# A change to a kernel

A Trainium2 kernel in raw Bass. Each change is traced through the code before it is run; then its result is given, and at the end why.

## The inputs

From the reference program:

~~~python
kernel_name = 'mk_early_fusion_d1_tok_img512_r4_4524a9'
~~~

The reference program's inputs, by name, type and shape:

~~~text
x: float32 [64, 3, 96, 96]
txt: float32 [64, 128, 128]
L0_tok_W_main: float32 [64, 768]
L0_tok_b_main: float32 [64]
L0_tok_W_sx: float32 [16, 768]
L0_tok_b_sx: float32 [16]
L0_tok_W_sy: float32 [16, 768]
L0_tok_b_sy: float32 [16]
L0_tok_ln_g: float32 [128]
L0_tok_ln_b: float32 [128]
L0_attn_Wqkv: float32 [384, 128]
L0_attn_bqkv: float32 [384]
L0_attn_Wproj: float32 [128, 128]
L0_attn_bproj: float32 [128]
L0_ffn_ln1_g: float32 [128]
L0_ffn_ln1_b: float32 [128]
L0_ffn_wq: float32 [128, 128]
L0_ffn_wk: float32 [128, 128]
L0_ffn_wv: float32 [128, 128]
L0_ffn_wo: float32 [128, 128]
L0_ffn_ln2_g: float32 [128]
L0_ffn_ln2_b: float32 [128]
L0_ffn_wr: float32 [128, 64]
L0_ffn_w1: float32 [64, 128, 512]
L0_ffn_b1: float32 [64, 512]
L0_ffn_w2: float32 [64, 512, 128]
L0_ffn_b2: float32 [64, 128]
~~~

## The kernel

This version passes the check below. Parts that the changes do not touch are left out, as marked.

~~~python
from contextlib import ExitStack
import concourse.bass as bass
from concourse import mybir
F32 = mybir.dt.float32
U32 = mybir.dt.uint32
BF16 = mybir.dt.bfloat16
ALU = mybir.AluOpType
ACT = mybir.ActivationFunctionType
AX = mybir.AxisListType
B = 64
NP = 6
IMG = 36
TXT = 128
N = IMG + TXT
H = 128
HALF = N // 2
NH = 8
HD = H // NH
E = 64
# ... lines 20 to 26 stand in the diff
EPS = 1e-5
# ... lines 28 to 35 stand in the diff
PARTS = ((0, SPLIT), (SPLIT, HALF))
def program(nc, x, txt, w_tok, b_tok, ln_g, ln_b, moves, ident_d, tri, rope, w_qk0, b_qk0, w_v0, b_v0,
            w_o0, w_qk1, one_row, w_v1, w_o1, g1, be1, g2, be2, w_r, w1, b1, w2, b2, out):
    with ExitStack() as ctx:
        def sb(name, shape, dt=F32):
            return ctx.enter_context(nc.sbuf_tensor(name, shape, dt))
# ... lines 42 to 48 stand in the diff
        ident = sb("ident", [128, 128])
        trif = sb("trif", [HALF, HALF])
        trib = sb("trib", [HALF, HALF], BF16)
        allb = sb("allb", [HALF, HALF], BF16)
        movem = sb("movem", [128, 4, 128])
        wtok = sb("wtok", [128, 6, 128])
        btok = sb("btok", [128, 1])
# ... lines 56 to 73 left out
        iota = sb("iota", [HALF, E])
        zeros = sb("zeros", [128, 2 * ROW])
        mhalf = sb("mhalf", [128, 8])
        b1c = sb("b1c", [128, E, FC])
        def two(name, shape, dt=F32):
            return [sb(f"{name}{p}", shape, dt) for p in range(2)]
# ... lines 80 to 85 left out
        x2 = two("x2", [HALF, 2, 2, ROW])
        ln = range(3)
# ... lines 88 to 93 left out
        rt = two("rt", [128, 8, N])
        qk = two("qk", [128, 4, N])
        qkb = two("qkb", [128, 4, N], BF16)
        keys = two("keys", [128, 4, 2, N])
        qm = two("qm", [128, 2, N])
        mx = two("mx", [HALF, 2, NH * 32])
# ... lines 100 to 106 stand in the diff
        oT = two("oT", [128, 2, N])
        lg = two("lg", [HALF, 2, E])
        v8 = two("v8", [HALF, 2, 8])
        i8 = two("i8", [HALF, 2, 8], U32)
        dif = two("dif", [HALF, 2])
        e2 = two("e2", [HALF, 2])
        ix = two("ix", [HALF, 2, 2])
        oh = two("oh", [HALF, 2, 2, E], BF16)
        ohs = two("ohs", [HALF, 2, E], BF16)
        before = two("before", [HALF, 2, E])
        taken = two("taken", [HALF, E])
        sel = two("sel", [HALF, 2, 2, E])
        pos = two("pos", [HALF, 2, 2])
        keep = two("keep", [HALF, 2, 2])
        mnp = two("mnp", [HALF, 2, 2])
        slf = two("slf", [HALF, 2, 2])
        scu = two("scu", [HALF, 2, 2], U32)
# ... lines 124 to 128 left out
        with ExitStack() as early:
# ... lines 130 to 135 left out
            gpad = sa("gpad", [128, GRP, 8, 8])
            tok = sa("tok", [2 * IMG, 8, H])
            tok2 = sa("tok2", [2 * IMG, 8, H])
            tstat = sa("tstat", [2 * IMG, 8, 6])
            tmv = sa("tmv", [2 * IMG, 8, 2])
# ... lines 141 to 157 stand in the diff
        tmpd = [f[:, 12 * H:16 * H].rearrange("p (t c) -> p t c", t=4) for f in flat]
        patch_consts_in = sem("patch_consts_in")
        consts_in = sem("consts_in")
        xs_in = [sem(f"xs_in{i}") for i in range(2)]
        memset_done = sem("memset_done")
        iota_done = sem("iota_done")
        tables_step = sem("tables_step")
        slots_zeroed = sem("slots_zeroed")
        choices_zeroed = sem("choices_zeroed")
        patch_rows = sem("patch_rows")
        patch_ps = sem("patch_ps")
        patch_sb = sem("patch_sb")
        emb_ps = sem("emb_ps")
        emb_sb = sem("emb_sb")
        tokT_ps = sem("tokT_ps")
        tokT_sb = sem("tokT_sb")
        tok_ps = sem("tok_ps")
# ... lines 175 to 189 stand in the diff
        xin_ready = sems("xin_ready")
        xh2_step = sems("xh2_step")
# ... lines 192 to 211 left out
        h_ready = sems("h_ready")
# ... lines 213 to 223 left out
        taken_ready = sem("taken_ready")
        cnt_read = sems("cnt_read")
        slot_step = sems("slot_step")
# ... lines 227 to 243 stand in the diff
        fin_out = [sem(f"fin_out{p}") for p in range(BUFS)]
        patch_consts = [
            (ident[:, :], ident_d), (movem[:, :, :], moves.rearrange("s p n -> p s n")),
            (wtok[:, :, :], w_tok.rearrange("(k p) n -> p k n", p=128)), (btok[:, :], b_tok),
            (lng[:, :], ln_g.broadcast_to([2 * IMG, H])), (lnb[:, :], ln_b.broadcast_to([2 * IMG, H])),
# ... lines 249 to 256 left out
        def c1(n):
            return n + 1
        def c2(n, a):
            return n * 2 + (a + 1)
# ... lines 261 to 264 left out
        def n2(it, p):
            return it * 2 + (p + 1)
        def settled(eng):
            eng.sem_inc(waits_passed, 1)
        R = [ps[:, 4 * p:4 * p + 4, :] for p in range(2)]
        def bank(p, b, rows, c0, c1):
            return ps[0:rows, 4 * p + b, c0:c1]
        def schedule(eng, half, tail):
            last = B // 2 - 1
# ... lines 274 to 284 left out
        def patch_order(eng, patches, tokens_of):
            last = B // GRP // 2 - 1
            patches(0, 0)
            with eng.Fori(0, last) as m:
                patches(m, 1)
                tokens_of(m, 0)
                patches(m + 1, 0)
                tokens_of(m, 1)
# ... lines 293 to 313 stand in the diff
        @block.sync
        def _(sp):
            for s in fin_out:
                sp.sem_inc(s, 32)
            for dst, src in patch_consts:
                sp.dma_start(dst, src).then_inc(patch_consts_in, 16)
# ... lines 320 to 326 left out
            for dst, src in consts:
                sp.dma_start(dst, src).then_inc(consts_in, 16)
            with sp.Fori(0, B // GRP // 2 - 1) as m:
                for i in range(2):
                    sp.wait_ge(patch_rows, n2(m, i) + 1)
                    load_patches(m + 1, i)
            def load_image(p, image):
                sp.dma_start(hin[p][0:IMG, 0, :], tokens[image, :, :].rearrange("o n c -> (o n) c")).then_inc(hin_in[p], 16)
# ... lines 335 to 338 left out
            sp.wait_ge(tok_out, 16 + 16)
            for p in range(2):
                load_image(p, bass.ds(p, 1))
            sp.wait_ge(tok_out, 16 * 4 + 16)
            with sp.Fori(0, B // 2 - 1) as n:
                for p in range(2):
# ... lines 345 to 384 stand in the diff
                    o = out.rearrange("b (t q) c -> q (b t) c", t=2)
                    for q0, q1 in PARTS:
                        sp.dma_start(o[q0:q1, bass.ds(it * 16 + 4 * p, 4), :], fin[p][q0:q1, :, :]).then_inc(fin_out[p], 16)
            for p in range(BUFS):
# ... lines 389 to 395 stand in the diff
                def turn_chunk(k):
                    if not (first(m) and i == 0):
                        pe.wait_ge(patch_sb, m * 12 + (6 * i + k))
                        pe.wait_ge(tok_sb, m * 2 + i)
                    elif k > 1:
                        pe.wait_ge(patch_sb, k)
# ... lines 402 to 404 left out
                    ins.then_inc(patch_ps, 1)
                pe.wait_ge(patch_rows, n2(m, i) + 1)
                turn_chunk(0)
                for k in range(6):
                    if k < 5:
                        turn_chunk(k + 1)
                    pe.wait_ge(patch_sb, m * 12 + (6 * i + k + 1) + 1)
# ... lines 412 to 526 left out
            def half(light, heavy, more=True):
                lp, la, lnum = light
                if heavy:
                    hp, ha, hn = heavy
# ... lines 531 to 585 left out
            def tail(n):
# ... lines 587 to 590 left out
                    logits(p, n)
                for p in range(2):
# ... lines 593 to 626 stand in the diff
                act.sem_inc(s, 1)
            act.wait_ge(memset_done, 1)
            act.wait_ge(patch_consts_in, 16 * len(patch_consts))
            with act.Fori(0, 2) as it:
                for i in range(2):
                    act.wait_ge(emb_ps, it * 2 + (i + 1) + 1)
                    act.wait_ge(tokT_ps, it * 2 + i + 1)
                    for j in range(NP):
                        ins = act.activation(gpad[:, :, 1:7, 1 + j],
# ... lines 636 to 648 stand in the diff
                act.activation(pT[p][:, s, 4 * half:4 * half + 4, :].rearrange("p (b g) n -> p b (g n)", b=2),
                               R[p][0:HALF, 2 * half:2 * half + 2, 0:2 * N], ACT.Exp, scale=SCALE).then_inc(exp_done[p], 1)
            def copy_turned(p, a, n):
                act.wait_ge(xT_ps[p], c2(n, a))
# ... lines 653 to 657 left out
            def copy_rows(p, n):
                act.wait_ge(x2T_ps[p], c1(n))
                act.activation(x2T[p][:, :], bank(p, 1, 128, 0, N), ACT.Identity).then_inc(x2T_ready[p], 1)
            def copy_logits(p, n):
                act.wait_ge(lg_ps[p], c1(n))
# ... lines 663 to 668 left out
            def half(light, heavy, more=True):
                lp, la, lnum = light
                if heavy:
                    hp, ha, hn = heavy
# ... lines 673 to 703 left out
                elif more:
                    act.wait_ge(qk_roped[lp], c1(lnum))
# ... lines 706 to 708 left out
                if heavy and ha == 0 and not first(hn):
                    copy_logits(hp, hn - 1)
                    act.wait_ge(idx_ready[hp], c1(hn - 1))
                    act.activation(e2[hp][:, :], dif[hp][:, :], ACT.Exp).then_inc(e2_ready[hp], 1)
            def tail(n):
# ... lines 714 to 716 left out
                    copy_logits(p, n)
                for p in range(2):
# ... lines 719 to 733 stand in the diff
                    act.wait_ge(fin_ready, it * BUFS + (p + 1))
                    for q0, q1 in PARTS:
                        act.dma_start(yl[p][q0:q1, :, :, :], y[q0:q1, bass.ds(it * 16 + 4 * p, 4)]).then_inc(yl_in[p], 16)
        @block.gpsimd
        def _(pool):
            pool.memset(mhalf[:, :], -0.5)
            pool.iota(iota[:, :], [[1, E]], base=0, channel_multiplier=0, allow_small_or_imprecise_dtypes=True
                      ).then_inc(iota_done, 1)
            pool.wait_ge(iota_done, 1)
            settled(pool)
            for n, s in enumerate([tok_out, *ey_out]):
                pool.dma_start(scratch[n:n + 1, :], iota[0:1, :]).then_inc(s, 16)
            with pool.Fori(0, 4) as it:
# ... lines 747 to 769 stand in the diff
                pool.wait_ge(ve_ready[l][p], count)
# ... lines 771 to 777 stand in the diff
                pool.wait_ge(ve_ready[1][p], n * 2 + 1)
                pool.tensor_tensor(rs[1][p][:, :, 1], ve[1][p][:, :, 1], mhalf[0:HALF, 0:2], ALU.pow
                                   ).then_inc(rs_ready[1][p], 1)
            def normalize(l, p, n, src, out, done):
                pool.wait_ge(rs_ready[l][p], n * 2 + 2 if l == 1 else c1(n))
                settled(pool)
# ... lines 784 to 786 left out
                ins.then_inc(done[p], 1)
            def expert_rows(p, n):
                pool.wait_ge(h_ready[p], c2(n, 1))
# ... lines 790 to 794 left out
                pool.tensor_tensor(xh2[p][:, :, :], xh2[p][:, :, :], g2r[:, None, :].broadcast_to([HALF, 2, H]),
                                   ALU.mult).then_inc(xh2_step[p], 1)
                if not first(n):
                    pool.wait_ge(scat_out[p], n * 64)
                    settled(pool)
                pool.tensor_scalar(x2[p][:, :, :, H], x2[p][:, :, :, H], float(4 * N), None, ALU.add)
                pool.wait_ge(xh2_step[p], n * 2 + 2)
                pool.tensor_tensor(x2[p][:, :, :, 0:H], xh2[p][:, :, None, :].broadcast_to([HALF, 2, 2, H]),
# ... lines 803 to 813 stand in the diff
                lp, la, lnum = light
                next_image = heavy and heavy[1] == 1 and not (isinstance(heavy[2], int) and heavy[2] == B // 2 - 1)
# ... lines 816 to 824 left out
                else:
                    if more:
                        pool.wait_ge(rope_step[lp], lnum * 3 + 3)
                        pool.tensor_tensor(qk[lp][:, :, :], rt[lp][:, 0:4, :], rt[lp][:, 4:8, :], ALU.add
                                           ).then_inc(qk_roped[lp], 1)
                    if not first(lnum):
# ... lines 831 to 840 stand in the diff
                deviations(0, p, 0)
# ... lines 842 to 860 stand in the diff
            dve.memset(allb[:, :], 1.0)
            dve.memset(taken[0][:, :], 0.0).then_inc(taken_ready, 1)
            for p in range(2):
                dve.memset(bank(p, 0, 128, 2 * N, 32 * BLOCKS), 1.0)
                dve.memset(keys[p][:, :, :, :], 0.0)
# ... lines 866 to 868 left out
            def gather_patches(m, i):
                dve.wait_ge(xs_in[i], m * (16 * GRP) + 16 * GRP)
                dve.wait_ge(patch_ps, m * 12 + 6 * i + 1)
# ... lines 872 to 874 left out
                ins.then_inc(patch_rows, 1)
            def patches(m, i):
                for k in range(6):
                    dve.wait_ge(patch_ps, m * 12 + (6 * i + k + 1) + 1)
                    if k < 2:
                        dve.wait_ge(emb_ps, m * 2 + i + 1)
                    b = 6 * (k % 2)
                    dve.tensor_copy(xT[k % 2][:, :, :], ps[:, b:b + 2, 0:288]).then_inc(patch_sb, 1)
            def tokens_of(m, i, more=True):
                dve.wait_ge(tok_ps, m * 2 + (i + 1) + 1)
                dve.wait_ge(tok_out, m * 32 + (16 * i + 16))
                dve.tensor_copy(tok[:, :, :].rearrange("p (g q) c -> p g (q c)", g=2), ps[0:2 * IMG, 6:8, :]
                                ).then_inc(tok_sb, 1)
                dve.wait_ge(tok_sb, m * 2 + (i + 1) + 1)
# ... lines 889 to 892 left out
                settled(dve)
                for q in range(8):
                    ins = dve.bn_aggr(tmv[:, q, :], tstat[:, q, :])
# ... lines 896 to 902 stand in the diff
                ins.then_inc(tok_norm, 1)
            gather_patches(0, 0)
            def first_patches(m, i):
                patches(m, i)
                if first(m) and i == 0:
# ... lines 908 to 910 left out
            dve.tensor_copy(trib[:, :], trif[:, :]).then_inc(tables_step, 1)
            for g in range(4):
                dve.tensor_scalar(ropeb[:, g, :], ropet[:, g, :], bqk0[:, g:g + 1], None, ALU.mult)
                dve.tensor_scalar(rt[0][:, g, :], ropet[:, 4 + g, :], bqk0[:, 4 + g:5 + g], onerow[:, 0:1] if g >= 2 else 0.0,
                                  ALU.mult, ALU.add).then_inc(tables_step, 1)
            dve.wait_ge(tables_step, 5)
            dve.tensor_tensor(ropeb[:, :, :], ropeb[:, :, :], rt[0][:, 0:4, :], ALU.add).then_inc(tables_step, 1)
            dve.wait_ge(iota_done, 1)
# ... lines 919 to 930 stand in the diff
                    ins = dve.tensor_scalar(out[p][:, t, :], src[p][:, t, :], mv[l][p][:, t, 0:1], rs[l][p][:, t, c:c + 1],
                                            ALU.subtract, ALU.mult)
                ins.then_inc(done[p], 1)
            def add_residual(p, a, n):
                dve.wait_ge(y_ps[p], c2(n, a))
                if a == 1:
                    dve.wait_ge(xin_ready[p], c1(n))
                    if not first(n):
                        dve.wait_ge(resid_ready[p], c1(n - 1))
                        dve.wait_ge(xh2_step[p], n * 2)
                dve.tensor_tensor((h1 if a == 0 else xm)[p][:, :, :],
                                  bank(p, 2, HALF, 0, 2 * H).rearrange("p (t c) -> p t c", t=2),
                                  (hin if a == 0 else xin)[p][:, :, :], ALU.add).then_inc(h_ready[p], 1)
                dve.wait_ge(h_ready[p], c2(n, a))
# ... lines 945 to 950 left out
            def top_two(p, n):
# ... lines 952 to 969 left out
                dve.tensor_tensor(ohs[p][:, :, :], oh[p][:, :, 0, :], oh[p][:, :, 1, :], ALU.add).then_inc(ohs_ready[p], 1)
            def read_counts(p, n):
                dve.wait_ge(cnt_ps[p], c1(n))
# ... lines 973 to 977 left out
                dve.wait_ge(cnt_read[p], c1(n))
                dve.sem_inc(taken_ready, 1)
            def find_slots(p, n):
                dve.tensor_tensor(sel[p][:, :, :, :], before[p][:, :, None, :].broadcast_to([HALF, 2, 2, E]),
                                  oh[p][:, :, :, :], ALU.mult).then_inc(slot_step[p], 1)
                dve.wait_ge(slot_step[p], n * 7 + 1)
                dve.tensor_reduce(pos[p][:, :, :], sel[p][:, :, :, :], AX.X, ALU.add).then_inc(slot_step[p], 1)
                dve.wait_ge(slot_step[p], n * 7 + 2)
# ... lines 986 to 992 stand in the diff
                    dve.wait_ge(scat_out[p], n * 64)
                dve.tensor_tensor(scu[p][:, :, :], slf[p][:, :, :], off[p][:, :, :], ALU.add).then_inc(scu_ready[p], 1)
                dve.wait_ge(e2_ready[p], c1(n))
                dve.tensor_scalar(gt[p][:, :, 1], e2[p][:, :], 1.0, None, ALU.add).then_inc(slot_step[p], 1)
# ... lines 997 to 999 left out
                dve.tensor_tensor(gt[p][:, :, 1], gt[p][:, :, 0], e2[p][:, :], ALU.mult).then_inc(slot_step[p], 1)
                dve.wait_ge(slot_step[p], n * 7 + 7)
                dve.tensor_tensor(gate[:, bass.ds(n * 8 + 4 * p, 4)], gt[p][:, :, :].rearrange("p t k -> p (t k)"),
                                  keep[p][:, :, :].rearrange("p t k -> p (t k)"), ALU.mult).then_inc(gate_done[p], 1)
            def denominators(p, a, n):
                dve.wait_ge(o_ps[p], c2(n, a))
# ... lines 1006 to 1088 left out
                dve.wait_ge(hin_in[p], 48)
                statistics(0, p, 0, hin)
# ... lines 1091 to 1123 stand in the diff
                for p in range(BUFS):
                    dve.wait_ge(yl_in[p], it * 32 + 32)
                    dve.wait_ge(fin_out[p], it * 32 + 32)
                    for t in range(4):
                        ins = dve.scalar_tensor_tensor(tmpd[p][:, t, :], yl[p][:, t, 0, :],
                                                       gate[:, bass.ds(it * 32 + (8 * p + 2 * t), 1)],
                                                       resid[:, bass.ds(it * 16 + (4 * p + t), 1), :].rearrange("p o c -> p (o c)"),
                                                       ALU.mult, ALU.add)
                    ins.then_inc(fin_step, 1)
                    dve.wait_ge(fin_step, it * BUFS + (p + 1))
# ... lines 1134 to 1160 left out
    before = np.triu(np.ones((HALF, HALF), np.float32), 1)
# ... lines 1162 to 1188 left out
    one = np.zeros((128, 1), np.float32)
# ... lines 1190 to 1212 left out
~~~

## The check

Each version is built for the chip and then run in the instruction-level simulator with its race detector on. The run must end, and the outputs must be finite and agree with the reference within bounds. A version can fail by a data race, a semaphore race, a deadlock, NaN or inf, wrong values, a read of memory that it has not written, or a refusal by the build. The simulator fills memory that was never written with NaN and refuses most reads of bytes that still belong to an earlier tile. The race detector takes semaphore waits and drains, with what follows from them, as order. Queue order serves between TensorE's matmuls and transposes, except in the row-tile case below; on another engine it does not order a compute instruction's write after an earlier compute instruction's read, whatever the distance. It also counts as data races, when nothing orders them, two engines on one PSUM bank and 32-partition quadrant, reads included; two matmuls from different row tiles of one tiling mode into one bank and quadrant; and two Pool instructions in which different Q7 cores both read or both write the same 16 partitions, the cores being counted from each operand's start partition. A wait on an engine's compute instruction covers its earlier compute instructions. Most reads of SBUF or PSUM bytes last written under another tensor's name are refused, padding included.

## Change 1, to the kernel above

~~~diff
--- before.py
+++ after.py
@@ -20,7 +20,6 @@
 F = 512
 FC = F // 128
 CAP = 2 * (B * N * 2 // E)
-SLOTS = E * CAP
 ROW = H + 1
 CHOICES = B * N * 2
 SCALE = HD ** -0.5
@@ -28,8 +27,12 @@
 GRP = 16
 BLOCKS = -(-2 * N // 32)
 ROWS = GRP * NP
-MAIN = CAP // 128
-TAIL = CAP - MAIN * 128
+STEPS = -(-CAP // 128)
+STRIDE = STEPS * 128
+SLOTS = E * STRIDE
+LASTROW = STRIDE - 128
+BLOCKS_MAX = (E + (CHOICES - 1) // 128 + 3) // 4 * 4
+RING = 4
 BIG = 65536.0
 BUFS = 4
 SPLIT = HALF // 16 * 16
@@ -42,7 +45,7 @@
         def sem(name):
             return ctx.enter_context(nc.semaphore(name))
         tokens = nc.dram_tensor("tokens", [B, IMG, H], F32).ap()
-        slots_x = nc.dram_tensor("slots_x", [SLOTS, ROW], F32).ap()
+        slots_x = nc.dram_tensor("slots_x", [SLOTS + 128, ROW], F32).ap()
         scratch = nc.dram_tensor("scratch", [8, E], F32).ap()
         choice_y = nc.dram_tensor("choice_y", [CHOICES, H], F32).ap()
         ps = ctx.enter_context(nc.psum_tensor("ps", [128, 8, 512], F32))
@@ -100,7 +103,18 @@
         va = two("va", [HALF, 2, NH, 32])
         big = two("big", [128, FC * CAP])
         pT = [b[0:HALF, :].rearrange("p (s h n) -> p s h n", s=2, h=NH) for b in big]
-        hT = [b[:, :].rearrange("p (f c) -> p f c", f=FC) for b in big]
+        cut = lambda b, o, n: big[b][:, o:o + n]
+        ex = [cut(0, i * ROW, ROW) for i in range(RING)]
+        eT = [cut(0, 516 + i * 128, 128) for i in range(2)]
+        hT = [cut(0, 772 + i * F, F).rearrange("p (f c) -> p f c", f=FC) for i in range(2)]
+        w1c = [k[:, :, :, :].rearrange("p j g n -> p (j g n)")[:, 0:F] for k in keys]
+        count64 = cut(0, 1796, BLOCKS_MAX)
+        ended = cut(0, 1796 + BLOCKS_MAX, BLOCKS_MAX)
+        ey = [cut(1, i * H, H) for i in range(RING)]
+        b2r = cut(1, RING * H, RING * H).rearrange("p (b h) -> p b h", h=H)
+        tab = cut(1, 2 * RING * H, 6 * BLOCKS_MAX).rearrange("p (t n) -> p t n", t=6)
+        chunk, expert = tab[0:1, 0, :], tab[0:1, 1, :]
+        row_u, bank_u, expert_u, wait_u = (tab[0:1, t, :].bitcast(U32) for t in range(2, 6))
         sums = two("sums", [128, BLOCKS, 32])
         inv = two("inv", [128, BLOCKS])
         rc = two("rc", [128, 32 * BLOCKS])
@@ -141,17 +155,13 @@
             tve = sa("tve", [2 * IMG, 8])
             trs = sa("trs", [2 * IMG, 8])
         spare = sb("spare", [128, 32 * H])
-        w1s = [spare[:, p * 1024:p * 1024 + F] for p in range(2)]
-        w2s = [spare[:, p * 1024 + F:p * 1024 + 2 * F].rearrange("p (f h) -> p f h", h=H) for p in range(2)]
-        b2s = [spare[:, 2048 + p * H:2048 + (p + 1) * H] for p in range(2)]
-        ex = [spare[:, 2304 + p * MAIN * ROW:2304 + (p + 1) * MAIN * ROW].rearrange("p (c h) -> p c h", h=ROW)
-              for p in range(2)]
-        ext = two("ext", [TAIL, ROW])
-        number = two("number", [128, MAIN + 1])
-        em = two("em", [128, MAIN + 1])
-        eu = two("eu", [128, MAIN + 1], U32)
-        eT = [k[:, :, :, :].rearrange("p j g n -> p (j g n)")[:, 0:CAP] for k in keys]
-        ey = [r[:, :, :].rearrange("p g n -> p (g n)")[:, 0:(MAIN + 1) * H].rearrange("p (c h) -> p c h", h=H) for r in rt]
+        wring = spare[:, :].rearrange("p (b w) -> p b w", b=RING)
+        eu = [sb(f"eu{p}", [128, 1], U32) for p in range(RING)]
+        number = [sb(f"number{p}", [128, 1]) for p in range(RING)]
+        own = sb("own", [E, 2 * E])
+        nblk = sb("nblk", [E, 4])
+        ringw = sb("ringw", [E, 2])
+        end_u = sb("end_u", [1, E], U32)
         flat = [b[0:HALF, :] for b in big] + [spare[0:HALF, p * 16 * H:(p + 1) * 16 * H] for p in range(2)]
         yl = [f[:, 0:8 * H].rearrange("p (t k c) -> p t k c", t=4, k=2) for f in flat]
         fin = [f[:, 8 * H:12 * H].rearrange("p (t c) -> p t c", t=4) for f in flat]
@@ -175,15 +185,13 @@
         tok_sb = sem("tok_sb")
         tok_stat = sem("tok_stat")
         tok_step = sem("tok_step")
-        tok_rs = sem("tok_rs")
         tok_norm = sem("tok_norm")
         tok_out = sem("tok_out")
         waits_passed = sem("waits_passed")
         def sems(name):
             return [sem(f"{name}{p}") for p in range(2)]
         hin_in = sems("hin_in")
-        stat_done = [sems(f"stat_done_{l}") for l in ln]
-        mv_ready = [sems(f"mv_ready_{l}") for l in ln]
+        stat_step = [sems(f"stat_step_{l}") for l in ln]
         ve_ready = [sems(f"ve_ready_{l}") for l in ln]
         rs_ready = [sems(f"rs_ready_{l}") for l in ln]
         xh_ready = sems("xh_ready")
@@ -227,17 +235,18 @@
         scu_ready = sems("scu_ready")
         gate_done = sems("gate_done")
         scat_out = sems("scat_out")
-        first_in = sems("first_in")
-        second_in = sems("second_in")
+        weights_in = sem("weights_in")
+        rows_in = [sem(f"rows_in{p}") for p in range(RING)]
+        number_done = sem("number_done")
+        table_step = sem("table_step")
+        table_ps = sem("table_ps")
         eT_ps = sem("eT_ps")
         eT_ready = sem("eT_ready")
         h_ps = sem("h_ps")
         gelu_done = sem("gelu_done")
         ey_ps = sem("ey_ps")
         ey_ready = sem("ey_ready")
-        em_ready = sem("em_ready")
-        rows_used = sem("rows_used")
-        ey_out = sems("ey_out")
+        ey_out = [sem(f"ey_out{p}") for p in range(RING)]
         yl_in = [sem(f"yl_in{p}") for p in range(BUFS)]
         fin_step = sem("fin_step")
         fin_ready = sem("fin_ready")
@@ -293,21 +302,24 @@
             patches(last, 1)
             tokens_of(last, 0, False)
             tokens_of(last, 1, False)
-        def expert_order(eng, turned, first_part, second_part):
-            last = E // 2 - 1
+        def block_order(eng, turned, first_part, second_part):
+            def step(m, p):
+                q, r = (p + 1) // RING, (p + 2) // RING
+                first_part(m + q, (p + 1) % RING)
+                turned(m + r, (p + 2) % RING)
+                second_part(m, p)
+            last = BLOCKS_MAX // RING - 1
             turned(0, 0)
             first_part(0, 0)
             turned(0, 1)
             with eng.Fori(0, last) as m:
-                first_part(m, 1)
-                turned(m + 1, 0)
-                second_part(m, 0)
-                first_part(m + 1, 0)
-                turned(m + 1, 1)
-                second_part(m, 1)
-            first_part(last, 1)
-            second_part(last, 0)
-            second_part(last, 1)
+                for p in range(RING):
+                    step(m, p)
+            step(last, 0)
+            step(last, 1)
+            first_part(last, 3)
+            second_part(last, 2)
+            second_part(last, 3)
         def first(n):
             return isinstance(n, int) and n == 0
         block = ctx.enter_context(nc.Block())
@@ -345,40 +357,24 @@
                     sp.wait_ge(h_ready[p], c2(n, 0))
                     load_image(p, bass.ds(n * 2 + (2 + p), 1))
             for p in range(2):
-                sp.wait_ge(scat_out[p], 64 * (B // 2))
-            def load_slots(p, e):
-                rows = slots_x.rearrange("(e s) h -> e s h", s=CAP)[e, :, :]
-                sp.dma_start(ex[p][:, :, :], rows[:, 0:MAIN * 128, :].rearrange("o (q c) h -> (o q) c h", c=MAIN)
-                             ).then_inc(first_in[p], 16)
-                sp.dma_start(ext[p][:, :], rows[:, MAIN * 128:CAP, :].rearrange("o q h -> (o q) h")
-                             ).then_inc(first_in[p], 16)
-            def load_first(p, e):
-                sp.dma_start(w1s[p][:, :], w1[e, :, :].rearrange("o h f -> (o h) f")).then_inc(first_in[p], 16)
-            def load_second(p, e):
-                sp.dma_start(w2s[p][:, :, :], w2[e, :, :].rearrange("o (q c) h -> (o q) c h", c=FC)).then_inc(second_in[p], 16)
-                sp.dma_start(b2s[p][:, :], b2[e, :].broadcast_to([128, H])).then_inc(second_in[p], 16)
-            for p in range(2):
-                load_slots(p, bass.ds(p, 1))
-                load_first(p, bass.ds(p, 1))
-                load_second(p, bass.ds(p, 1))
-            def follow(m, p):
-                sp.wait_ge(rows_used, n2(m, p))
-                load_slots(p, bass.ds(m * 2 + (2 + p), 1))
-                sp.wait_ge(h_ps, m * 8 + (4 * p + 4))
-                load_first(p, bass.ds(m * 2 + (2 + p), 1))
-            def follow_second(m, p):
-                sp.wait_ge(ey_ready, m * 2 + (p + 2))
-                load_second(p, bass.ds(m * 2 + (2 + p), 1))
-            last = E // 2 - 2
-            follow(0, 0)
-            with sp.Fori(0, last) as it:
-                follow(it, 1)
-                follow_second(it, 0)
-                follow(it + 1, 0)
-                follow_second(it, 1)
-            follow(last, 1)
-            follow_second(last, 0)
-            follow_second(last, 1)
+                sp.wait_ge(h_ready[p], c2(B // 2 - 1, 1))
+            def load_weights(m, b):
+                e = bass.ds(m * RING + b, 1)
+                sp.dma_start(wring[:, b, 0:F], w1[e, :, :].rearrange("o h f -> (o h) f")).then_inc(weights_in, 16)
+                sp.dma_start(wring[:, b, F:2 * F].rearrange("p (f h) -> p f h", h=H),
+                             w2[e, :, :].rearrange("o (q c) h -> (o q) c h", c=FC)).then_inc(weights_in, 16)
+                sp.dma_start(b2r[:, b, :], b2[e, :].broadcast_to([128, H])).then_inc(weights_in, 16)
+                sp.wait_ge(weights_in, m * (48 * RING) + 48 * (b + 1))
+                settled(sp)
+            for b in range(RING):
+                load_weights(0, b)
+            sp.wait_ge(table_step, 13)
+            with sp.Fori(0, E // RING - 1) as m:
+                for b in range(RING):
+                    done = sp.value_load(end_u[0:1, bass.ds(m * RING + b, 1)], min_val=3, max_val=BLOCKS_MAX + 2)
+                    sp.wait_ge(ey_ready, done)
+                    settled(sp)
+                    load_weights(m + 1, b)
             with sp.Fori(0, B // 8) as it:
                 for p in range(BUFS):
                     sp.wait_ge(fin_ready, it * BUFS + (p + 1 + BUFS))
@@ -389,7 +385,7 @@
                 sp.wait_ge(fin_out[p], 32 * (B // 8) + 32)
         @block.tensor
         def _(pe):
-            for s in (tokT_ps, tok_ps, patch_ps, emb_ps,):
+            for s in (tokT_ps, tok_ps, patch_ps, emb_ps, ey_ps):
                 pe.sem_inc(s, 1)
             pe.wait_ge(patch_consts_in, 16 * len(patch_consts))
             def patches(m, i):
@@ -593,34 +589,37 @@
                     pe.wait_ge(lg_ready[p], c1(n))
                     counts(p, n)
             schedule(pe, half, tail)
+            def block_tables():
+                pe.wait_ge(table_step, 6)
+                pe.matmul(ps[0:E, 6, 0:1], own[:, E:2 * E], nblk[:, 2:3], start=True, stop=True)
+                pe.matmul(ps[0:1, 6, E:2 * E], nblk[:, 2:3], own[:, E:2 * E], start=True, stop=True).then_inc(table_ps, 1)
+                pe.wait_ge(table_step, 8)
+                pe.matmul(ps[0:1, 6, 0:BLOCKS_MAX], ringw[:, 0:1], ended[0:E, :], start=True, stop=True)
+                pe.matmul(ps[0:1, 6, BLOCKS_MAX:2 * BLOCKS_MAX], ringw[:, 1:2], ended[0:E, :], start=True, stop=True)
+                pe.matmul(ps[0:1, 7, 0:BLOCKS_MAX], nblk[:, 2:3], ended[0:E, :], start=True, stop=True).then_inc(table_ps, 1)
+                pe.wait_ge(table_step, 13)
+            block_tables()
             def turn_slots(m, p):
-                pe.wait_ge(first_in[p], m * 48 + 48)
-                pe.wait_ge(eT_ready, m * 2 + p + 1)
-                for c in range(MAIN):
-                    pe.transpose(ps[:, c // 4, (c % 4) * 128:(c % 4 + 1) * 128], ex[p][:, c, 0:H], ident[:, :])
-                pe.transpose(ps[:, 1, 128:128 + TAIL], ext[p][:, 0:H], ident[0:TAIL, 0:TAIL]).then_inc(eT_ps, 1)
+                pe.wait_ge(rows_in[p], m * 16 + 16)
+                pe.wait_ge(eT_ready, m * 4 + p + 1)
+                pe.transpose(ps[:, p % 2, 0:128], ex[p][:, 0:H], ident[:, :]).then_inc(eT_ps, 1)
             def first_product(m, p):
-                pe.wait_ge(eT_ready, n2(m, p) + 1)
+                pe.wait_ge(eT_ready, m * 4 + p + 3)
                 for f in range(FC):
-                    if not (first(m) and p == 0 and f == 0):
-                        pe.wait_ge(gelu_done, m * 8 + (4 * p + f))
-                    hp = 2 + 2 * (f % 2)
-                    for g in range(2):
-                        ins = pe.matmul(ps[:, hp + g, 0:CAP // 2], w1s[p][:, f:F:FC],
-                                        eT[p][:, g * (CAP // 2):(g + 1) * (CAP // 2)], start=True, stop=True)
-                    ins.then_inc(h_ps, 1)
+                    if not (first(m) and p == 0):
+                        pe.wait_ge(gelu_done, m * 16 + (4 * p + f - 3) + 1)
+                    pe.matmul(ps[:, 2 + f, 0:128], w1c[p % 2][:, f:F:FC], eT[p % 2][:, :], start=True, stop=True).then_inc(h_ps, 1)
             def second_product(m, p):
-                pe.wait_ge(second_in[p], m * 32 + 32)
-                pe.wait_ge(gelu_done, m * 8 + (4 * p + 4) + 1)
-                pe.wait_ge(ey_ready, m * 2 + p + 1)
-                for c in range(MAIN + 1):
-                    rows = 128 if c < MAIN else TAIL
-                    for f in range(FC):
-                        ins = pe.matmul(ps[0:rows, 6 + c // 4, (c % 4) * 128:(c % 4 + 1) * 128],
-                                        hT[p][:, f, c * 128:c * 128 + rows], w2s[p][:, f, :],
-                                        start=(f == 0), stop=(f == FC - 1))
+                b = pe.value_load(bank_u[:, bass.ds(m * RING + p, 1)], min_val=0, max_val=RING - 1)
+                pe.wait_ge(ey_ready, m * 4 + p + 1)
+                for f in range(FC):
+                    if f == 0:
+                        pe.wait_ge(gelu_done, m * 16 + (4 * p + 4) + 1)
+                    ins = pe.matmul(ps[:, 6 + p % 2, 0:128], hT[p % 2][:, f, :],
+                                    wring[:, bass.ds(b, 1), F + f * H:F + (f + 1) * H].rearrange("p o h -> p (o h)"),
+                                    start=(f == 0), stop=(f == FC - 1))
                 ins.then_inc(ey_ps, 1)
-            expert_order(pe, turn_slots, first_product, second_product)
+            block_order(pe, turn_slots, first_product, second_product)
         @block.scalar
         def _(act):
             for s in (emb_sb, tokT_sb, gelu_done,):
@@ -636,13 +635,17 @@
                                              ps[:, 2 + j // 3, (j % 3) * ROWS:(j % 3 + 1) * ROWS].rearrange("p (b i) -> p b i", i=NP),
                                              ACT.Identity)
                     ins.then_inc(emb_sb, 1)
-                    part = SLOTS // 128 // (B // GRP)
-                    act.dma_start(slots_x.rearrange("(q s w) h -> q s (w h)", q=128, w=2)[
-                        :, bass.ds((it * 2 + i) * (part // 2), part // 2), :],
-                        zeros[:, None, :].broadcast_to([128, part // 2, 2 * ROW])).then_inc(slots_zeroed, 16)
+                    part = CAP // (B // GRP)
+                    act.dma_start(slots_x[0:SLOTS, :].rearrange("(e s) h -> e s h", e=E)[
+                        :, bass.ds((it * 2 + i) * part, part), :].rearrange("e (s w) h -> e s (w h)", w=2),
+                        zeros[0:E, None, :].broadcast_to([E, part // 2, 2 * ROW])).then_inc(slots_zeroed, 16)
                     act.wait_ge(tokT_ps, it * 2 + (i + 1) + 1)
                     act.wait_ge(tok_ps, it * 2 + i + 1)
                     act.activation(tokT[:, :, :], ps[:, 4:6, 0:288], ACT.Identity, bias=btok[:, 0:1]).then_inc(tokT_sb, 1)
+            act.dma_start(slots_x[SLOTS:SLOTS + 128, :], zeros[:, 0:ROW]).then_inc(slots_zeroed, 16)
+            act.dma_start(slots_x[0:SLOTS, :].rearrange("(e s) h -> e s h", e=E)[:, CAP:STRIDE, :].rearrange(
+                "e (s w) h -> e s (w h)", w=2), zeros[0:E, None, :].broadcast_to([E, (STRIDE - CAP) // 2, 2 * ROW])
+                ).then_inc(slots_zeroed, 16)
             act.wait_ge(consts_in, 16 * len(consts))
             def exponentials(p, a, n, s, half):
                 act.wait_ge(st_ps[p], c8(n, a, s, half))
@@ -719,15 +722,30 @@
                     act.wait_ge(idx_ready[p], c1(n))
                     act.activation(e2[p][:, :], dif[p][:, :], ACT.Exp).then_inc(e2_ready[p], 1)
             schedule(act, half, tail)
+            def load_rows(m, p):
+                at = act.value_load(row_u[:, bass.ds(m * RING + p, 1)], min_val=0, max_val=SLOTS)
+                act.dma_start(ex[p][:, :], slots_x[bass.ds(at, 128), :]).then_inc(rows_in[p], 16)
+            act.wait_ge(table_step, 13)
+            act.wait_ge(slots_zeroed, 16 * (B // GRP) + 32)
+            for p in range(2):
+                act.wait_ge(scat_out[p], 64 * (B // 2))
+            for p in range(RING):
+                load_rows(0, p)
             def hidden(m, p):
+                e = act.value_load(expert_u[:, bass.ds(m * RING + p, 1)], min_val=0, max_val=E - 1)
                 for f in range(FC):
-                    act.wait_ge(h_ps, m * 8 + (4 * p + f + 1))
-                    act.activation(hT[p][:, f, :].rearrange("p (g n) -> p g n", g=2),
-                                   ps[:, 2 + 2 * (f % 2):4 + 2 * (f % 2), 0:CAP // 2], ACT.Gelu_apprx_tanh,
-                                   bias=b1c[:, bass.ds(m * 2 + p, 1), f]).then_inc(gelu_done, 1)
-            expert_order(act, lambda m, p: None, hidden, lambda m, p: None)
-            for p in range(2):
-                act.wait_ge(ey_out[p], 96 * (E // 2) + 16)
+                    act.wait_ge(h_ps, m * 16 + (4 * p + f + 1))
+                    if f == 0 and not (first(m) and p == 0):
+                        act.wait_ge(ey_ps, m * 4 + p)
+                    act.activation(hT[p % 2][:, f, :], ps[:, 2 + f, 0:128], ACT.Gelu_apprx_tanh,
+                                   bias=b1c[:, bass.ds(e, 1), f]).then_inc(gelu_done, 1)
+            def following_rows(m, p):
+                if not (isinstance(m, int) and m == BLOCKS_MAX // RING - 1):
+                    act.wait_ge(number_done, m * 4 + p + 1)
+                    load_rows(m + 1, p)
+            block_order(act, lambda m, p: None, hidden, following_rows)
+            for p in range(RING):
+                act.wait_ge(ey_out[p], 16 * (BLOCKS_MAX // RING) + 16)
             y = choice_y.rearrange("(t q k) c -> q t k c", q=HALF, k=2)
             with act.Fori(0, B // 8) as it:
                 for p in range(BUFS):
@@ -747,23 +765,23 @@
                 pool.wait_ge(tok_norm, it * 2 + 1)
                 settled(pool)
                 pool.tensor_scalar(tve[:, :], tmv[:, :, 1], EPS, None, ALU.add).then_inc(tok_step, 1)
-                pool.wait_ge(tok_step, it * 3 + 1)
-                pool.tensor_tensor(trs[:, :], tve[:, :], mhalf[0:2 * IMG, 0:8], ALU.pow).then_inc(tok_rs, 1)
+                pool.wait_ge(tok_step, it * 4 + 1)
+                pool.tensor_tensor(trs[:, :], tve[:, :], mhalf[0:2 * IMG, 0:8], ALU.pow).then_inc(tok_step, 1)
                 pool.wait_ge(tok_norm, it * 2 + 2)
                 settled(pool)
                 g = lng[:, None, :].broadcast_to([2 * IMG, 8, H])
                 b = lnb[:, None, :].broadcast_to([2 * IMG, 8, H])
                 pool.tensor_tensor(tok2[:, :, :], tok[:, :, :], g, ALU.mult).then_inc(tok_step, 1)
-                pool.wait_ge(tok_step, it * 3 + 2)
+                pool.wait_ge(tok_step, it * 4 + 3)
                 pool.tensor_tensor(tok[:, :, :], tok2[:, :, :], b, ALU.add).then_inc(tok_step, 1)
-                pool.wait_ge(tok_step, it * 3 + 3)
+                pool.wait_ge(tok_step, it * 4 + 4)
                 settled(pool)
                 pool.dma_start(tokens[bass.ds(it * GRP, GRP), :, :].rearrange("(q b) n c -> (b n) q c", b=2),
                                tok[:, :, :]).then_inc(tok_out, 16)
             pool.wait_ge(consts_in, 16 * len(consts))
             settled(pool)
             def deviations(l, p, n):
-                pool.wait_ge(mv_ready[l][p], c1(n))
+                pool.wait_ge(stat_step[l][p], n * 2 + 2)
                 settled(pool)
                 pool.tensor_scalar(ve[l][p][:, :, 0], mv[l][p][:, :, 1], EPS, None, ALU.add).then_inc(ve_ready[l][p], 1)
                 count = n * 2 + 2 if l == 1 else c1(n)
@@ -771,7 +789,7 @@
                 pool.tensor_tensor(rs[l][p][:, :, 0], ve[l][p][:, :, 0], mhalf[0:HALF, 0:2], ALU.pow
                                    ).then_inc(rs_ready[l][p], 1)
             def deviations_twice(p, n):
-                pool.wait_ge(mv_ready[1][p], c1(n))
+                pool.wait_ge(stat_step[1][p], n * 2 + 2)
                 settled(pool)
                 pool.tensor_scalar(ve[1][p][:, :, 1], mv[1][p][:, :, 1], 1.0 + EPS, EPS * EPS, ALU.mult, ALU.add
                                    ).then_inc(ve_ready[1][p], 1)
@@ -803,11 +821,11 @@
                                    be2r[:, None, None, :].broadcast_to([HALF, 2, 2, H]), ALU.add).then_inc(x2_ready[p], 1)
             def scatter(p, n):
                 pool.wait_ge(scu_ready[p], c1(n))
-                pool.wait_ge(slots_zeroed, 16 * (B // GRP))
+                pool.wait_ge(slots_zeroed, 16 * (B // GRP) + 32)
                 settled(pool)
                 for t in range(2):
                     for k in range(2):
-                        pool.indirect_dma_start(slots_x[:, :], bass.IndirectOffsetOnAxis(ap=scu[p][:, t, k:k + 1], axis=0),
+                        pool.indirect_dma_start(slots_x[0:SLOTS, :], bass.IndirectOffsetOnAxis(ap=scu[p][:, t, k:k + 1], axis=0),
                                                 x2[p][:, t, k, :], None, bounds_check=SLOTS - 1, oob_is_err=False
                                                 ).then_inc(scat_out[p], 16)
             def half(light, heavy, more=True):
@@ -831,10 +849,12 @@
                         expert_rows(lp, lnum - 1)
             def tail(n):
                 expert_rows(1, n)
+                pool.iota(count64[0:E, :], [[1, BLOCKS_MAX]], base=0, channel_multiplier=0,
+                          allow_small_or_imprecise_dtypes=True).then_inc(iota_done, 1)
                 for p in range(2):
                     scatter(p, n)
             for p in range(2):
-                pool.iota(x2[p][:, :, :, H], [[2 * HALF, 2], [1, 2]], base=2 * N * p + 1 - 4 * N, channel_multiplier=2,
+                pool.iota(x2[p][:, :, :, H], [[2 * HALF, 2], [1, 2]], base=2 * N * p - 4 * N - int(BIG), channel_multiplier=2,
                           allow_small_or_imprecise_dtypes=True).then_inc(iota_done, 1)
             pool.wait_ge(iota_done, 3)
             for p in range(2):
@@ -842,19 +862,19 @@
             schedule(pool, half, tail)
             pool.wait_ge(choices_zeroed, 16 * (B // 2))
             settled(pool)
-            with pool.Fori(0, E // 2) as it:
-                for p in range(2):
-                    pool.wait_ge(ey_ready, n2(it, p) + 1)
+            with pool.Fori(0, BLOCKS_MAX // RING) as it:
+                for p in range(RING):
+                    pool.wait_ge(ey_ready, it * RING + (p + 3))
                     settled(pool)
-                    for c in range(MAIN + 1):
-                        m = 128 if c < MAIN else TAIL
-                        pool.indirect_dma_start(choice_y[:, :], bass.IndirectOffsetOnAxis(ap=eu[p][0:m, c:c + 1], axis=0),
-                                                ey[p][0:m, c, :], None, bounds_check=CHOICES - 1, oob_is_err=False
-                                                ).then_inc(ey_out[p], 16)
+                    pool.indirect_dma_start(choice_y[:, :], bass.IndirectOffsetOnAxis(ap=eu[p][:, 0:1], axis=0),
+                                            ey[p][:, :], None, bounds_check=CHOICES - 1, oob_is_err=False
+                                            ).then_inc(ey_out[p], 16)
         @block.vector
         def _(dve):
-            for s in (patch_sb, tok_sb, patch_rows, eT_ready, ey_ready):
+            for s in (patch_sb, tok_sb, patch_rows):
                 dve.sem_inc(s, 1)
+            for s in (eT_ready, ey_ready):
+                dve.sem_inc(s, 2)
             dve.sem_inc(fin_ready, BUFS)
             dve.memset(zeros[:, :], 0.0)
             dve.memset(gpad[:, :, :, :], 0.0)
@@ -896,7 +916,7 @@
                 ins.then_inc(tok_norm, 1)
                 if more:
                     gather_patches(m + 1, i)
-                dve.wait_ge(tok_rs, m * 2 + (i + 1))
+                dve.wait_ge(tok_step, m * 8 + (4 * i + 2))
                 for q in range(8):
                     ins = dve.tensor_scalar(tok[:, q, :], tok[:, q, :], tmv[:, q, 0:1], trs[:, q:q + 1],
                                             ALU.subtract, ALU.mult)
@@ -919,12 +939,12 @@
             def statistics(l, p, n, src):
                 for t in range(2):
                     ins = dve.bn_stats(stat[l][p][:, t, :], src[p][:, t, :])
-                ins.then_inc(stat_done[l][p], 1)
-                dve.wait_ge(stat_done[l][p], c1(n))
+                ins.then_inc(stat_step[l][p], 1)
+                dve.wait_ge(stat_step[l][p], n * 2 + 1)
                 settled(dve)
                 for t in range(2):
                     ins = dve.bn_aggr(mv[l][p][:, t, :], stat[l][p][:, t, :])
-                ins.then_inc(mv_ready[l][p], 1)
+                ins.then_inc(stat_step[l][p], 1)
             def normalize(l, p, n, src, c, out, done):
                 dve.wait_ge(rs_ready[l][p], n * 2 + 1 if l == 1 else c1(n))
                 for t in range(2):
@@ -986,7 +1006,7 @@
                 dve.tensor_scalar(keep[p][:, :, :], pos[p][:, :, :], float(CAP), None, ALU.is_lt)
                 dve.tensor_scalar(mnp[p][:, :, :], pos[p][:, :, :], float(CAP - 1), None, ALU.min).then_inc(slot_step[p], 1)
                 dve.wait_ge(slot_step[p], n * 7 + 3)
-                dve.scalar_tensor_tensor(slf[p][:, :, :], ix[p][:, :, :], float(CAP), mnp[p][:, :, :], ALU.mult, ALU.add)
+                dve.scalar_tensor_tensor(slf[p][:, :, :], ix[p][:, :, :], float(STRIDE), mnp[p][:, :, :], ALU.mult, ALU.add)
                 dve.tensor_scalar(off[p][:, :, :], keep[p][:, :, :], -BIG, BIG, ALU.mult, ALU.add).then_inc(slot_step[p], 1)
                 dve.wait_ge(slot_step[p], n * 7 + 4)
                 if not first(n):
@@ -1091,33 +1111,62 @@
             for p in range(2):
                 normalize(0, p, 0, hin, 0, xh, xh_ready)
             schedule(dve, half, tail)
+            def block_tables():
+                dve.tensor_tensor(own[:, 0:E], taken[0][0:E, :], ident[0:E, 0:E], ALU.mult)
+                dve.tensor_tensor(own[:, E:2 * E], trif[0:E, 0:E], ident[0:E, 0:E], ALU.add)
+                dve.memset(ringw[:, 0:1], 1.0)
+                dve.tensor_reduce(nblk[:, 3:4], ident[0:E, RING - 1:E:RING], AX.X, ALU.add).then_inc(table_step, 1)
+                dve.wait_ge(table_step, 1)
+                dve.tensor_scalar(ringw[:, 1:2], nblk[:, 3:4], -float(RING), 1.0, ALU.mult, ALU.add)
+                dve.tensor_reduce(nblk[:, 0:1], own[:, 0:E], AX.X, ALU.add).then_inc(table_step, 1)
+                dve.wait_ge(table_step, 2)
+                dve.tensor_scalar(nblk[:, 1:2], nblk[:, 0:1], 1.0 / 128, None, ALU.mult).then_inc(table_step, 1)
+                dve.wait_ge(table_step, 3)
+                dve.tensor_scalar(own[:, 0:STEPS - 1], iota[0:E, 1:STEPS], nblk[:, 1:2], None, ALU.is_lt
+                                  ).then_inc(table_step, 1)
+                dve.wait_ge(table_step, 4)
+                dve.tensor_reduce(nblk[:, 3:4], own[:, 0:STEPS - 1], AX.X, ALU.add).then_inc(table_step, 1)
+                dve.wait_ge(table_step, 5)
+                dve.tensor_scalar(nblk[:, 2:3], nblk[:, 3:4], 1.0, None, ALU.add).then_inc(table_step, 1)
+                dve.wait_ge(table_ps, 1)
+                dve.tensor_copy(nblk[:, 3:4], ps[0:E, 6, 0:1]).then_inc(table_step, 1)
+                dve.tensor_scalar(end_u[:, :], ps[0:1, 6, E:2 * E], 2.0, None, ALU.add)
+                dve.wait_ge(iota_done, 4)
+                dve.wait_ge(table_step, 7)
+                dve.tensor_scalar(ended[0:E, :], count64[0:E, :], nblk[:, 3:4], None, ALU.is_ge).then_inc(table_step, 1)
+                dve.wait_ge(table_ps, 2)
+                past, turn_of, begun = ps[0:1, 6, 0:BLOCKS_MAX], ps[0:1, 6, BLOCKS_MAX:2 * BLOCKS_MAX], ps[0:1, 7, 0:BLOCKS_MAX]
+                dve.tensor_tensor(chunk, count64[0:1, :], begun, ALU.subtract).then_inc(table_step, 1)
+                dve.tensor_scalar(expert, past, float(E - 1), None, ALU.min).then_inc(table_step, 1)
+                dve.tensor_scalar(expert_u, past, float(E - 1), None, ALU.min)
+                dve.tensor_copy(bank_u, turn_of)
+                dve.wait_ge(table_step, 10)
+                dve.tensor_scalar(wait_u, expert, 48.0, 48.0, ALU.mult, ALU.add)
+                dve.tensor_scalar(chunk, chunk, 128.0, float(LASTROW), ALU.mult, ALU.min).then_inc(table_step, 1)
+                dve.wait_ge(table_step, 11)
+                dve.scalar_tensor_tensor(chunk, past, float(STRIDE), chunk, ALU.mult, ALU.add).then_inc(table_step, 1)
+                dve.wait_ge(table_step, 12)
+                dve.tensor_scalar(row_u, chunk, float(SLOTS), None, ALU.min).then_inc(table_step, 1)
+            block_tables()
             def copy_slots(m, p):
-                dve.wait_ge(eT_ps, n2(m, p))
-                dve.tensor_copy(eT[p][:, 0:512], ps[:, 0, :])
-                dve.tensor_copy(eT[p][:, 512:CAP], ps[:, 1, 0:CAP - 512]).then_inc(eT_ready, 1)
-                dve.wait_ge(first_in[p], m * 48 + 48)
-                dve.tensor_copy(number[p][:, 0:MAIN], ex[p][:, :, H])
-                dve.tensor_copy(number[p][0:TAIL, MAIN:], ext[p][:, H:]).then_inc(rows_used, 1)
-            def destinations(m, p):
-                dve.wait_ge(rows_used, n2(m, p))
-                dve.wait_ge(ey_out[p], m * 96 + 16)
-                dve.tensor_scalar(em[p][:, 0:MAIN], number[p][:, 0:MAIN], 0.5, BIG, ALU.is_lt, ALU.mult)
-                dve.tensor_scalar(em[p][0:TAIL, MAIN:], number[p][0:TAIL, MAIN:], 0.5, BIG, ALU.is_lt, ALU.mult
-                                  ).then_inc(em_ready, 1)
-                dve.wait_ge(em_ready, n2(m, p))
-                dve.scalar_tensor_tensor(eu[p][:, 0:MAIN], number[p][:, 0:MAIN], -1.0, em[p][:, 0:MAIN], ALU.add, ALU.add)
-                dve.scalar_tensor_tensor(eu[p][0:TAIL, MAIN:], number[p][0:TAIL, MAIN:], -1.0, em[p][0:TAIL, MAIN:],
-                                         ALU.add, ALU.add)
+                loaded = dve.value_load(wait_u[:, bass.ds(m * RING + p, 1)], min_val=48, max_val=48 * E)
+                b = dve.value_load(bank_u[:, bass.ds(m * RING + p, 1)], min_val=0, max_val=RING - 1)
+                dve.wait_ge(weights_in, loaded)
+                if not (first(m) and p < 2):
+                    dve.wait_ge(h_ps, m * 16 + (4 * p - 4))
+                dve.tensor_copy(w1c[p % 2], wring[:, bass.ds(b, 1), 0:F].rearrange("p o f -> p (o f)"))
+                dve.wait_ge(eT_ps, m * 4 + p + 1)
+                dve.tensor_copy(eT[p % 2][:, :], ps[:, p % 2, 0:128]).then_inc(eT_ready, 1)
+                dve.tensor_copy(number[p][:, :], ex[p][:, H:ROW]).then_inc(number_done, 1)
             def results(m, p):
-                dve.wait_ge(ey_ps, n2(m, p))
-                dve.wait_ge(second_in[p], m * 32 + 32)
-                bb = b2s[p][:, None, :]
-                dve.tensor_tensor(ey[p][:, 0:4, :], ps[:, 6, :].rearrange("p (c h) -> p c h", c=4),
-                                  bb.broadcast_to([128, 4, H]), ALU.add)
-                dve.tensor_tensor(ey[p][:, 4, :], ps[:, 7, 0:H], b2s[p][:, :], ALU.add)
-                dve.tensor_tensor(ey[p][0:TAIL, 5, :], ps[0:TAIL, 7, H:2 * H], b2s[p][0:TAIL, :], ALU.add
-                                  ).then_inc(ey_ready, 1)
-            expert_order(dve, copy_slots, destinations, results)
+                b = dve.value_load(bank_u[:, bass.ds(m * RING + p, 1)], min_val=0, max_val=RING - 1)
+                dve.wait_ge(number_done, m * 4 + p + 1)
+                dve.wait_ge(ey_out[p], m * 16 + 16)
+                dve.tensor_scalar(eu[p][:, :], number[p][:, :], BIG, None, ALU.add)
+                dve.wait_ge(ey_ps, m * 4 + p + 2)
+                dve.tensor_tensor(ey[p][:, :], ps[:, 6 + p % 2, 0:128], b2r[:, bass.ds(b, 1), :].rearrange("p o h -> p (o h)"),
+                                  ALU.add).then_inc(ey_ready, 1)
+            block_order(dve, copy_slots, lambda m, p: None, results)
             for p in range(2):
                 dve.wait_ge(gate_done[p], B // 2)
             with dve.Fori(0, B // 8) as it:
~~~

### Trace

**Step 1. Hunks in order.**
- Constants: CAP=656, STEPS=6, STRIDE=768, SLOTS=49152, LASTROW=640, BLOCKS_MAX=(64+163+3)//4*4=228, RING=4.
- `slots_x` gains 128 rows past `SLOTS`.
- `big[0]` now holds ex, eT, hT, count64 and ended. `big[1]` holds ey, b2r and tab. `keys` holds w1c and `spare` holds wring. New small tensors: eu, number, own, nblk, ringw, end_u.
- Semaphores: tok_rs goes into tok_step, stat_done and mv_ready into stat_step. New ones: weights_in, rows_in, number_done, table_step, table_ps and two more ey_out.
- `block_order` replaces `expert_order`. SP loads a weight ring.
- PE, ACT, Pool and DVE run 228 blocks of 128 rows. DVE and PE build tables. Zeroing and choice numbers change.

**Step 2. Layout.** `big` has 4*656=2624 floats. In big[0], ex ends at 516, eT at 772, hT at 1796, count64 at 2024, ended at 2252. In big[1], ey ends at 512, b2r at 1024, tab at 1024+1368=2392. wring is 4*1024=4096, exactly `32 * H`. w1c needs 512 of the 1312 in `keys`. All fit. Semaphores: 13 go and 10 come, so the number falls.

**Step 3. Merged semaphores.** tok_step now rises four times per trip: tve, trs, tok2, tok. Pool waits it*4+1, +3 and +4. DVE waits m*8+4i+2, which with it=2m+i is the trs increment. The third cannot arrive early, because Pool first waits `tok_norm, it * 2 + 2`. stat_step rises to 2n+1 after bn_stats and 2n+2 after bn_aggr, and both Pool readers wait 2n+2. Uses in left-out lines cannot be checked.

**Step 4. Zeroing.** part=164, four parts cover rows 0..655 of each expert, as 82 pairs of 258 floats. The later DMAs cover 656..767 and 49152..49279. Total 64+32=96, which both scatter and ACT await.

**Step 5. Choice numbers.** The iota starts 4N+65536 low and gains 4N per n including n=0, so a row holds choice-65536. `eu` adds BIG and gives the choice. An empty row gives 65536, above CHOICES-1, and is dropped. A dropped slot index is at least 65536, above SLOTS-1. All are exact in fp32.

**Step 6. Table arithmetic.** own's diagonal picks each expert's count from taken[0]. That taken[0] is final after odd images rests on left-out lines. nblk[:,2] = 1 + #{k in 1..5: k < c/128}: c=0 gives 1, c=128 gives 1, c=129 gives 2, c over 640 gives 6. The sum is at most 227. With `np.triu(...,1)` plus identity, out[m] sums nblk over k<=m: the inclusive end. `past` counts ended experts, `begun` sums their blocks, turn_of = k - 4*#{ended e with e%4=3} = k mod 4. For a surplus block past=64, expert 63, bank 0, row min(49152+..., SLOTS)=49152: zeros, all dropped. Bank 0 then holds expert 60's weights, finite and harmless.

**Step 7. Table ordering.** Does DVE read its own results too early? Each producer is followed by a wait at its count: steps 1 to 8, then 10, 11, 12. wait_u and bank_u precede the increment to 11, which DVE waits for before going on, so its later `value_load`s are covered. nblk[:,3:4] is rewritten only after table_ps 1, which follows PE's wait at 6, so the old read is over. end_u's read of bank 6 precedes step 8, and PE rewrites bank 6 only after 8. Each `start=True` clears only bits, and no group remains open. Every DVE instruction has one PSUM input at most, and all operands start at partition 0.

**Step 8. count64 over pT[0].** Pool's iota stands after expert_rows(1, n), which waits h_ready[1] for the last image. That increment follows y_ps[1] from PE, behind image 0's products in the printed outline. DVE waits `iota_done, 4` = 1+2+1. SP writes b2r after both last h_ready, so pT[1] is finished too.

**Step 9. Block order by hand.** PE: T0 F0 T1, then F1 T2 S0, F2 T3 S1, and so on. DVE: C0 C1, then C2 R0. ACT: H0, then H1 L4. At p=3, first goes to (m+1,0) and turned to (m+1,1). The tail with m=56 gives F1 T2 S0, F2 T3 S1, F3, S2, S3: all 228 blocks once.

**Step 10. Counts for block j.**
- T waits eT_ready j+1, with initial 2: C(j-2) done, bank j%2 free.
- F waits j+3: C(j) done. It also waits gelu_done 4j+f-2, which with initial 1 is gelu (j-1,f).
- C waits h_ps 4j-4: F(j-2) done with w1c and eT.
- H waits ey_ps j, initial 1: S(j-2) done with hT.
- S waits ey_ready j+1, initial 2: R(j-2). R waits ey_ps j+2: S(j).
- Pool waits ey_ready j+3: R(j). R waits ey_out 16m+16: the scatter of j-4, after the 16 from scratch, whose rows 0..4 exist.

No cycle appears: S0 needs H0, H0 needs F0, F0 needs C0.

**Step 11. Same-engine write after read.** `number[p]` is read in R(j) and rewritten in C(j+4). Its own number_done waits reach only R(j-2) by then. But C(j+4) waits eT_ps for T(j+4), and PE issued F(j+3) before T(j+4), after waiting eT_ready for C(j+3). C(j+3) follows R(j) on DVE, so the read is ordered. The number copy comes after that eT_ps wait.

**Step 12. Row ring.** ACT loads j+4 into ex[p] after number_done j+1. DVE had waited on the transpose by then, so both readers are done. At m=56 following_rows does nothing. Highest start SLOTS plus 128 stays in `slots_x`.

**Step 13. Weight ring.** SP reloads bank b after ey_ready reaches end_u = end+2: every block of the expert finished. weights_in is waited to its full total after each expert, so partial DMA counts cannot mislead. Could C(j+2) await weights needing R(j)? Its expert is at most e(j)+2, whose load needs e(j)-2 ended, by block j-2 at latest. No deadlock. PE sees the weights through eT_ready.

**Step 14. Final stage.** yl, fin and tmpd overlay big and spare. ACT awaits all ey_out at 16*57+16=928, which follows the last R, which follows S and the weights wait 48*64=3072 of the surplus block. DVE's tmpd writes over tab follow the last register loads, by ey_ps.

**Step 15. Weighing.** No fault stands. The riskiest new access is DVE's rewrite of `number[p]`, closed by `pe.wait_ge(eT_ready, m * 4 + p + 3)` before the next transpose. Remaining doubt lies in taken[0]'s final state, left-out uses of renamed semaphores, and the build's register handling of `value_load`. The forecast is a pass.

Verdict before the run: it passes the check (chance of passing: 80 in 100).

### Result

The version passed the check. It also gave the right result on a Trainium2 chip.

## Why change 1 passed

A near version failed with a data race:

~~~text
RaceCondition: Single-core race (core 0)
WRITE(choice_y) without proper synchronization with prior op WRITE(choice_y) that updates ey_out3 to 80, but this WRITE only waited on ey_out3 >= 64. Both are SDMA packets (numbered per (queue, engine) ring, over the whole run, in the order their producers registered them): prior is packet #280 on SWDGE queue 0 (qPoolDynamic) engine 4; current is packet #281 on SWDGE queue 0 (qPoolDynamic) engine 0: different SDMA engines of one queue, and nothing but a waited semaphore orders packets across engines. Remedy: wait the earlier DMA's semaphore before issuing the later one, or keep every packet of [cut]
[cut]
~~~

From that version to this one (the hunks that bear on the fault; 3 others are left out):

~~~diff
--- before.py
+++ after.py
@@ -30,5 +29,7 @@
 ROWS = GRP * NP
 STEPS = -(-CAP // 128)
-LASTROW = CAP - 128
+STRIDE = STEPS * 128
+SLOTS = E * STRIDE
+LASTROW = STRIDE - 128
 BLOCKS_MAX = (E + (CHOICES - 1) // 128 + 3) // 4 * 4
 RING = 4
@@ -635,12 +636,15 @@
                                              ACT.Identity)
                     ins.then_inc(emb_sb, 1)
-                    part = SLOTS // 128 // (B // GRP)
-                    act.dma_start(slots_x[0:SLOTS, :].rearrange("(q s w) h -> q s (w h)", q=128, w=2)[
-                        :, bass.ds((it * 2 + i) * (part // 2), part // 2), :],
-                        zeros[:, None, :].broadcast_to([128, part // 2, 2 * ROW])).then_inc(slots_zeroed, 16)
+                    part = CAP // (B // GRP)
+                    act.dma_start(slots_x[0:SLOTS, :].rearrange("(e s) h -> e s h", e=E)[
+                        :, bass.ds((it * 2 + i) * part, part), :].rearrange("e (s w) h -> e s (w h)", w=2),
+                        zeros[0:E, None, :].broadcast_to([E, part // 2, 2 * ROW])).then_inc(slots_zeroed, 16)
                     act.wait_ge(tokT_ps, it * 2 + (i + 1) + 1)
                     act.wait_ge(tok_ps, it * 2 + i + 1)
                     act.activation(tokT[:, :, :], ps[:, 4:6, 0:288], ACT.Identity, bias=btok[:, 0:1]).then_inc(tokT_sb, 1)
             act.dma_start(slots_x[SLOTS:SLOTS + 128, :], zeros[:, 0:ROW]).then_inc(slots_zeroed, 16)
+            act.dma_start(slots_x[0:SLOTS, :].rearrange("(e s) h -> e s h", e=E)[:, CAP:STRIDE, :].rearrange(
+                "e (s w) h -> e s (w h)", w=2), zeros[0:E, None, :].broadcast_to([E, (STRIDE - CAP) // 2, 2 * ROW])
+                ).then_inc(slots_zeroed, 16)
             act.wait_ge(consts_in, 16 * len(consts))
             def exponentials(p, a, n, s, half):
@@ -1003,5 +1007,5 @@
                 dve.tensor_scalar(mnp[p][:, :, :], pos[p][:, :, :], float(CAP - 1), None, ALU.min).then_inc(slot_step[p], 1)
                 dve.wait_ge(slot_step[p], n * 7 + 3)
-                dve.scalar_tensor_tensor(slf[p][:, :, :], ix[p][:, :, :], float(CAP), mnp[p][:, :, :], ALU.mult, ALU.add)
+                dve.scalar_tensor_tensor(slf[p][:, :, :], ix[p][:, :, :], float(STRIDE), mnp[p][:, :, :], ALU.mult, ALU.add)
                 dve.tensor_scalar(off[p][:, :, :], keep[p][:, :, :], -BIG, BIG, ALU.mult, ALU.add).then_inc(slot_step[p], 1)
                 dve.wait_ge(slot_step[p], n * 7 + 4)
@@ -1141,5 +1145,5 @@
                 dve.tensor_scalar(chunk, chunk, 128.0, float(LASTROW), ALU.mult, ALU.min).then_inc(table_step, 1)
                 dve.wait_ge(table_step, 11)
-                dve.scalar_tensor_tensor(chunk, past, float(CAP), chunk, ALU.mult, ALU.add).then_inc(table_step, 1)
+                dve.scalar_tensor_tensor(chunk, past, float(STRIDE), chunk, ALU.mult, ALU.add).then_inc(table_step, 1)
                 dve.wait_ge(table_step, 12)
                 dve.tensor_scalar(row_u, chunk, float(SLOTS), None, ALU.min).then_inc(table_step, 1)
~~~

The easiest place to break is an expert's sixth block. Pool's scatters to `choice_y` on different slots have no completion wait between neighbours: `results` waits only for the scatter of its own slot four blocks back. Blocks fewer than four apart must therefore name disjoint choices.

In the near version `LASTROW = CAP - 128` is 528. Chunk 4 covers rows 512 to 639. Chunk 5 is clamped from 640 to 528 and covers 528 to 655, so 112 rows, 528 to 639, are scattered twice.

The message fits. `ey_out3` reaches 80 by the scatter of block 15 (16 from `scratch`, then four scatters). The wait for 64 is the one in that block's own `results`. The later write is likely block 16. The message does not name the blocks, nor that they are chunks 4 and 5 of one expert. The rule that only a waited semaphore orders packets across engines is in the message and in the Trainium skill's DMA page.

Now `STRIDE = STEPS * 128` is 768 and `LASTROW = STRIDE - 128` is 640, so the clamp cuts no sixth block. Both `slf` and `chunk` use `float(STRIDE)`, so writer and reader agree. Rows 656 to 767 are zeroed from `CAP:STRIDE`. Their number plus `BIG` is 65536, above `CHOICES - 1`, and is dropped.

Both near writes should carry the same values, so harm on a chip is doubtful; not run.

The trace in hindsight. The forecast was right, but the real risk was only partly closed. Step 1 gives the stride and `LASTROW` 640, step 6 gives six blocks, and step 5 drops empty rows. No step asks whether two blocks scatter the same choice without order.

Step 7 is false: "nblk[:,3:4] is rewritten only after table_ps 1". It is also rewritten by the `tensor_reduce` after `dve.wait_ge(table_step, 4)`, which covers the earlier `ringw` read.

Step 2's "13 go and 10 come" holds only net of renames: 19 go and 16 come, three fewer either way.

Steps 3, 6 and 8 rested partly on left-out lines. The pass settles for this run the doubts about `taken[0]`, the renamed semaphores and the build's handling of `value_load`.

To carry over. When a fixed region is cut into 128-row blocks whose results are scattered without a wait between blocks, check that a clamped last block repeats no rows of the block before. If the region is padded instead, check that writer and reader share the stride and the padding is initialised and dropped.
